# A change to a kernel

A Trainium2 kernel in raw Bass. Each change is traced through the code before it is run; then its result is given, and at the end why.

## The inputs

From the reference program:

~~~python
kernel_name = 'mk_xattn_ffn_d1_seqx_r8_90b915'
~~~

The reference program's inputs, by name, type and shape:

~~~text
x: float32 [2, 512, 128]
ctx_1024: float32 [2, 77, 128]
L0_xattn_Wq: float32 [128, 128]
L0_xattn_bq: float32 [128]
L0_xattn_Wk: float32 [128, 128]
L0_xattn_bk: float32 [128]
L0_xattn_Wv: float32 [128, 128]
L0_xattn_bv: float32 [128]
L0_xattn_Wo: float32 [128, 128]
L0_xattn_bo: float32 [128]
L0_ffn_switch_w: float32 [128, 8]
L0_ffn_switch_b: float32 [8]
L0_ffn_w1: float32 [8, 128, 512]
L0_ffn_b1: float32 [8, 512]
L0_ffn_w2: float32 [8, 512, 128]
L0_ffn_b2: float32 [8, 128]
~~~

## The kernel

This version passes the check below. Parts that the changes do not touch are left out, as marked.

~~~python
from contextlib import ExitStack
import numpy as np
import concourse.bass as bass
from concourse import mybir
P = 128
B, S, D = 2, 512, 128
SK = 77
H, DH = 16, 8
E, F = 8, 512
NTOK = B * S
C = NTOK // P
CB = S // P
G = 4
GD = D // G
HG = H // G
KT = 3
KR = -(-HG * SK // KT)
KC = KT * KR
FC = F // P
NX = C - 1
NT = E + NX
# ... lines 22 to 24 left out
MEAN, RSTD, PROB, TOK = D, D + 1, D + 2, D + 3
ROW = D + 4
# ... lines 27 to 29 left out
KW, KB, QB, IDENT = 0, D, D + G, D + G + 1
KMASK = IDENT + P
KSIGN = KMASK + HG
CTX = KSIGN + 1
NFIRST = CTX + B * SK
QW, VW, OW, RW = 0, D, 2 * D, 3 * D
NSECOND = 3 * D + E
# ... lines 37 to 47 stand in the diff
    t[:, 0:P] = np.eye(P)
    for h in range(HG):
        t[:, P + h] = (p % GD) // DH == h
    t[:, P + HG] = -((p // GD) % 2)
    return t
def constants():
    t = np.zeros((P, NCONST), np.float32)
    p = np.arange(P)
    for k in range(KT):
        for r in range(KR):
            key = k * KR + r
            if key < HG * SK:
# ... lines 60 to 70 stand in the diff
    ALU, ACT, AX = mybir.AluOpType, mybir.ActivationFunctionType, mybir.AxisListType.X
    ctx = ExitStack()
    with ctx:
        def sb(name, shape, dt=F32):
            return ctx.enter_context(nc.sbuf_tensor(name, shape, dt))
        def sem(name):
            return ctx.enter_context(nc.semaphore(name))
        x_sb = sb("x_sb", [P, C, D])
        w1st = sb("w1st", [P, NFIRST])
        w2nd = sb("w2nd", [P, NSECOND])
        cst = sb("cst", [P, NCONST])
        brow = sb("brow", [P, 2 * D + E])
        wkrep = sb("wkrep", [P, G, 4, GD])
        ctxrep = sb("ctxrep", [P, B, KC])
# ... lines 85 to 90 stand in the diff
        warm = sb("warm", [P, 2])
        stats = sb("stats", [P, C, 6])
        ln1 = sb("ln1", [P, C, 2])
        var_eps = sb("var_eps", [P, C])
        rstd1 = sb("rstd1", [P, C])
        xn = sb("xn", [P, C, D])
        xnT = sb("xnT", [P, B, S])
        q_part = sb("q_part", [P, B, 2, S], F32R)
        q_stack = sb("q_stack", [P, B, G, S], F32R)
        kf = sb("kf", [P, G, B * SK])
        kpart = sb("kpart", [P, G, B * SK], F32R)
        kblk = sb("kblk", [P, B, G, KC], F32R)
# ... lines 103 to 105 left out
        rows = sb("rows", [P, C, ROW])
        logit = sb("logit", [P, C, E])
        lmax = sb("lmax", [P, C])
        lsub = sb("lsub", [P, C, E])
        sig = sb("sig", [P, 2, C, E])
        lexp = sb("lexp", [P, C, E])
        lsum = sb("lsum", [P, C])
# ... lines 113 to 128 stand in the diff
        owner_f = sb("owner_f", [1, B, NX])
        owner_s = sb("owner_s", [1, NX])
        owner = sb("owner", [1, NX], I32)
        blank = sb("blank", [P, ROW])
        shared = sb("shared", [P, B * KT * G * S])
        probs = shared[0:KR, :].rearrange("p (b t g s) -> p b t g s", b=B, t=KT, g=G)
        srow, sxn, sxnT, y_sb, o_sb = (
            shared[:, NT * at:NT * (at + n)].rearrange("p (i n) -> p i n", i=NT)
            for at, n in ((0, ROW), (ROW, D), (ROW + D, P), (ROW + D + P, D), (ROW + 2 * D + P, D)))
        hT = shared[:, NT * (ROW + 3 * D + P):NT * (ROW + 3 * D + P) + 3 * F].rearrange("p (i n) -> p i n", i=3)
        w_sb = sb("w_sb", [P, NT, WCOLS])
        b2_sb = sb("b2_sb", [P, NT, D])
        pair = [ctx.enter_context(nc.psum_tensor(f"pair{i}", [P, 2, 512], F32)) for i in range(2)]
        bank = [ctx.enter_context(nc.psum_tensor(f"bank{i}", [P, 512], F32)) for i in range(4)]
        k_ps, v_ps = pair
        xT_ps = [bank[0], bank[1]]
        q_ps = bank[2]
# ... lines 146 to 156 stand in the diff
        h_ps = [pair[1][:, 0, :], pair[1][:, 1, :]]
        t_ps = [bank[0], bank[1]]
        f_ps = [bank[2], bank[3]]
        slots_dram = nc.dram_tensor("slots_dram", (NT * P, ROW), F32).ap()
        x_in = [sem(f"x_in{b}") for b in range(B)]
        first_in, second_in, cst_in, brow_in = sem("first_in"), sem("second_in"), sem("cst_in"), sem("brow_in")
        w_in, wx_in, b2_in = sem("w_in"), sem("wx_in"), sem("b2_in")
# ... lines 164 to 170 stand in the diff
        aggr_ok, rstd_ok, xn_ok, xT_ok, xT_copied = (sem("aggr_ok"), sem("rstd_ok"), sem("xn_ok"),
                                                     sem("xT_ok"), sem("xT_copied"))
        xb_ok = sem("xb_ok")
        k_ok, kpart_ok, kblk_ok, v_ok, v_read, vblk_ok = (sem("k_ok"), sem("kpart_ok"), sem("kblk_ok"),
                                                          sem("v_ok"), sem("v_read"), sem("vblk_ok"))
        q_ok, qhi_ok, qlo_ok, stack_ok = sem("q_ok"), sem("qhi_ok"), sem("qlo_ok"), sem("stack_ok")
        stacked = [sem(f"stacked{i}") for i in range(2)]
        score_ok, prob_ok, att_ok, att_copied = sem("score_ok"), sem("prob_ok"), sem("att_ok"), sem("att_copied")
        y_ok, x1_ok, aggr2_ok, rstd2_ok = sem("y_ok"), sem("x1_ok"), sem("aggr2_ok"), sem("rstd2_ok")
        x1T_ok, x1T_copied, logit_ok, logit_read = sem("x1T_ok"), sem("x1T_copied"), sem("logit_ok"), sem("logit_read")
        lsub_ok, sig_ok, chosen_ok, rank_ok, rank_read = (sem("lsub_ok"), sem("sig_ok"), sem("chosen_ok"),
                                                          sem("rank_ok"), sem("rank_read"))
        slot_ok, owner_ok, prob_row_ok = sem("slot_ok"), sem("owner_ok"), sem("prob_row_ok")
        sxn_ok, sT_ok, sT_copied, h_ok, gelu_ok, f_ok, f_read, o_ok = (
            sem("sxn_ok"), sem("sT_ok"), sem("sT_copied"), sem("h_ok"), sem("gelu_ok"), sem("f_ok"),
            sem("f_read"), sem("o_ok"))
# ... lines 187 to 192 left out
        def _(sp):
            xv = x.rearrange("(c p) d -> p c d", p=P)
            sp.dma_start(x_sb[:, 0:CB, :], xv[:, 0:CB, :]).then_inc(x_in[0], 16)
            sp.dma_start(w2nd[:], w_second).then_inc(second_in, 16)
            sp.dma_start(x_sb[:, CB:C, :], xv[:, CB:C, :]).then_inc(x_in[1], 16)
            sp.dma_start(cst[:], const).then_inc(cst_in, 16)
            sp.dma_start(brow[:], rows_1.to_broadcast([P, 2 * D + E])).then_inc(brow_in, 16)
            sp.wait_ge(blank_ok, 2)
            sp.dma_start(slots_dram.rearrange("(n p) r -> p n r", p=P), blank[:].unsqueeze(1).to_broadcast([P, NT, ROW])
                         ).then_inc(blanked, 16)
            for e in range(0, E, 2):
                sp.dma_start(w_sb[:, e:e + 2, :], weights[e:e + 2].rearrange("e p n -> p e n")).then_inc(w_in, 16)
            sp.dma_start(b2_sb[:, 0:E, :], b2.rearrange("e d -> (e d)").unsqueeze(0).to_broadcast([P, E * D])
                         .rearrange("p (e d) -> p e d", e=E)).then_inc(b2_in, 16)
            sp.wait_ge(sent, 16 * C)
            for i, (a, z) in enumerate(srow_parts):
                sp.dma_start(srow[:, a:z, :], slots_dram[a * P:z * P, :].rearrange("(n p) r -> p n r", p=P)
                             ).then_inc(srow_in[i], 16)
            sp.wait_ge(owner_ok, 1)
            for i in range(NX):
                e = sp.value_load(owner[0:1, i:i + 1], min_val=0, max_val=E - 1)
                sp.dma_start(w_sb[:, E + i, :], weights[bass.ds(e, 1)].rearrange("e p n -> p (e n)")).then_inc(wx_in, 16)
                sp.dma_start(b2_sb[:, E + i, :], b2[bass.ds(e, 1)].to_broadcast([P, D])).then_inc(wx_in, 16)
# ... lines 216 to 221 stand in the diff
            gp.memset(blank[:], 0.0).then_inc(blank_ok, 1)
            pool.wait_ge(blank_ok, 1)
            gp.memset(blank[:, TOK:TOK + 1].bitcast(I32), NTOK).then_inc(blank_ok, 1)
            gp.iota(rows[:, :, TOK:TOK + 1].bitcast(I32).rearrange("p c o -> p (c o)"), pattern=[[P, C]], base=0,
                    channel_multiplier=1).then_inc(tok_ok, 1)
            gp.memset(mean_w[:], 1.0 / D).then_inc(ones_ok, 1)
            gp.memset(kblk[:, :, :, HG * SK:KC].bitcast(F32), 0.0).then_inc(kblk_ok, 1)
            gp.memset(tri_bf[:], 1.0).then_inc(tri_ok, 1)
            for b in range(B):
                cs = slice(b * CB, (b + 1) * CB)
                pool.wait_ge(aggr_ok, b + 1)
                gp.tensor_scalar(var_eps[:, cs], ln1[:, cs, 1], EPS, None, ALU.add).then_inc(pool_step, 1)
                pool.wait_ge(pool_step, b + 1)
                if b == 0:
                    pool.wait_ge(half_ok, 1)
                gp.tensor_tensor(rstd1[:, cs], var_eps[:, cs], half[:, cs], ALU.pow).then_inc(rstd_ok, 1)
# ... lines 238 to 242 left out
            gp.tensor_tensor(bvm[:], cst[0:KR, VMASK:VMASK + KT * P].rearrange("p (t n) -> p t n", t=KT),
                             brow[0:KR, 0:D].unsqueeze(1).to_broadcast([KR, KT, P]), ALU.mult).then_inc(bvm_ok, 1)
            for b in range(B):
                cs = slice(b * CB, (b + 1) * CB)
                pool.wait_ge(xn_ok, (b + 1) * CB)
                gp.tensor_tensor(x_sb[:, cs, :], x_sb[:, cs, :], brow[:, D:2 * D].unsqueeze(1).to_broadcast([P, CB, D]),
                                 ALU.add).then_inc(xb_ok, 1)
            for b in range(B):
                cs = slice(b * CB, (b + 1) * CB)
                pool.wait_ge(aggr2_ok, b + 1)
# ... lines 253 to 263 stand in the diff
            for i in range(NT):
                pool.wait_ge(o_ok, i + 1)
                gp.indirect_dma_start(out, bass.IndirectOffsetOnAxis(ap=srow[:, i, TOK:TOK + 1].bitcast(I32), axis=0),
                                      o_sb[:, i, :], None, bounds_check=NTOK - 1, oob_is_err=False).then_inc(stored, 16)
            pool.wait_ge(stored, 16 * NT)
        @block.vector
# ... lines 270 to 279 stand in the diff
                    v.tensor_scalar(xn[:, c, :], x_sb[:, c, :], ln1[:, c, 0:1], rstd1[:, c:c + 1],
                                    ALU.subtract, ALU.mult).then_inc(xn_ok, 1)
            def moments(b):
                dve.wait_ge(x_in[b], 16)
                for c in range(b * CB, (b + 1) * CB):
                    ins = v.bn_stats(stats[:, c, :], x_sb[:, c, :])
                done(ins)
                for c in range(b * CB, (b + 1) * CB):
                    ins = v.bn_aggr(ln1[:, c, :], stats[:, c, :])
                ins.then_inc(aggr_ok, 1)
            def split_low(b):
                dve.wait_ge(qhi_ok, b + 1)
                v.scalar_tensor_tensor(q_part[:, b, 1, :], q_ps[:], w1st[:, QB:QB + 1], q_part[:, b, 0, :].bitcast(F32),
                                       ALU.add, ALU.subtract).then_inc(qlo_ok, 1)
            def copy_stack(n):
                dve.wait_ge(stack_ok, n + 1)
                v.tensor_copy(q_stack[:, n // G, n % G, :], stack_ps[n % 2][:]).then_inc(stacked[n % 2], 1)
            moments(0)
            dve.wait_ge(first_in, 16)
            dve.wait_ge(sel_zero, 1)
# ... lines 300 to 305 stand in the diff
                                 k_ps[:, :, 0:2 * B * SK].rearrange("p a (g k) -> p a g k", g=2),
                                 w1st[:, KB:KB + G].rearrange("p (a g) -> p a g", a=2).unsqueeze(3)
                                 .to_broadcast([P, 2, 2, B * SK]), ALU.add))
            done(v.tensor_copy(kpart[:], kf[:]))
            flat = "p g k -> p (g k)"
# ... lines 311 to 332 stand in the diff
            dve.wait_ge(bvm_ok, 1)
            for b in range(B):
                v.tensor_tensor(vblk[:, b].rearrange("p t n -> p (t n)"), vtmp[:, b, :],
# ... lines 336 to 360 stand in the diff
                                rows[:, cs, RSTD:RSTD + 1].to_broadcast(bc), ALU.mult).then_inc(logit_read, 1)
                dve.wait_ge(logit_read, b + 1)
                done(v.tensor_tensor(logit[:, cs, :], logit[:, cs, :],
# ... lines 364 to 427 stand in the diff
                                 cst[0:1, TILE_NO:TILE_NO + NX].unsqueeze(1).unsqueeze(3).to_broadcast([1, B, NX, E]), ALU.is_le))
            done(v.tensor_reduce(owner_f[:], cmp_t[:], AX, ALU.add))
            done(v.scalar_tensor_tensor(owner_s[:], owner_f[:, 0, :], E - 0.5, owner_f[:, 0, :], ALU.is_lt, ALU.mult))
            done(v.tensor_tensor(owner_s[:], owner_s[:], owner_f[:, 1, :], ALU.add))
            v.tensor_scalar(owner[:], owner_s[:], float(E - 1), None, ALU.min).then_inc(owner_ok, 1)
            def normalise(i):
# ... lines 434 to 436 left out
                v.tensor_scalar(sxn[:, i, :], srow[:, i, 0:D], srow[:, i, MEAN:MEAN + 1], srow[:, i, RSTD:RSTD + 1],
                                ALU.subtract, ALU.mult).then_inc(sxn_ok, 1)
# ... lines 439 to 441 left out
            def finish(i):
# ... lines 443 to 445 left out
                if i == E:
                    dve.wait_ge(wx_in, 32 * NX)
                v.tensor_tensor(y_sb[:, i, :], f_ps[i % 2][:, 0:D], b2_sb[:, i, :], ALU.add).then_inc(f_read, 1)
                dve.wait_ge(f_read, i + 1)
                v.scalar_tensor_tensor(o_sb[:, i, :], y_sb[:, i, :], srow[:, i, PROB:PROB + 1], srow[:, i, 0:D],
                                       ALU.mult, ALU.add).then_inc(o_ok, 1)
# ... lines 452 to 463 left out
        def _(act):
            a = nc.scalar
            act.dma_start(w1st[:], w_first).then_inc(first_in, 16)
            act.wait_ge(half_ok, 1)
# ... lines 468 to 471 left out
            for b in range(B):
                a.copy(ctxrep[:, b, 0:HG * SK].rearrange("p (h k) -> p h k", h=HG),
                       w1st[:, CTX + b * SK:CTX + (b + 1) * SK].unsqueeze(1).to_broadcast([P, HG, SK])).then_inc(ctxrep_ok, 1)
            def copy_xT(b):
                act.wait_ge(xT_ok, b + 1)
                a.copy(xnT[:, b, :], xT_ps[b][:]).then_inc(xT_copied, 1)
            def split_high(b):
                act.wait_ge(q_ok, b + 1)
                a.activation(q_part[:, b, 0, :], q_ps[:], ACT.Identity, bias=w1st[:, QB:QB + 1]).then_inc(qhi_ok, 1)
            def copy_stack(n):
                act.wait_ge(stack_ok, n + 1)
                a.copy(q_stack[:, n // G, n % G, :], stack_ps[n % 2][:]).then_inc(stacked[n % 2], 1)
            def sigmoid(n):
                b, t, pr = units[n]
                act.wait_ge(score_ok, n + 1)
                a.activation(probs[:, b, t, 2 * pr:2 * pr + 2, :], pair[n % 2][0:KR, :, :], ACT.Sigmoid,
                             scale=float(DH) ** -0.5).then_inc(prob_ok, 1)
            def copy_attention(b):
                act.wait_ge(att_ok, b + 1)
                for c in range(CB):
# ... lines 492 to 499 stand in the diff
                act.wait_ge(lsub_ok, b + 1)
                for k, sign in enumerate((1.0, -1.0)):
# ... lines 502 to 512 stand in the diff
                if n == 0:
                    copy_stack(ACT_STACKS[1])
                if n == 1:
                    copy_xT(1)
                if n == 2:
# ... lines 518 to 527 stand in the diff
            for i in range(NT):
                act.wait_ge(h_ok, i + 1)
                if i >= 3:
                    act.wait_ge(f_ok, i - 2)
                if i == E:
                    act.wait_ge(wx_in, 32 * NX)
# ... lines 534 to 537 left out
        def _(pe):
            mm, tr = nc.tensor.matmul, nc.tensor.transpose
            ident = w1st[:, IDENT:IDENT + P]
            ones_bf = tri_bf[:, P:2 * P]
# ... lines 542 to 545 left out
            def transpose_x(b):
                for c in range(CB):
                    pe.wait_ge(xn_ok, b * CB + c + 1)
                    ins = tr(xT_ps[b][:, c * P:(c + 1) * P], xn[:, b * CB + c, :], ident)
                ins.then_inc(xT_ok, 1)
            def project_q(b):
                pe.wait_ge(xT_copied, b + 1)
                pe.wait_ge(second_in, 16)
                if b:
                    pe.wait_ge(qlo_ok, b)
                mm(q_ps[:], w2nd[:, QW:QW + D], xnT[:, b, :], start=True, stop=True).then_inc(q_ok, 1)
            def stack_q(n):
# ... lines 558 to 564 left out
                for k in range(2):
                    ins = mm(stack_ps[n % 2][:], sel[:, k, g].rearrange("p r d -> p (r d)"), q_part[:, b, k, :],
                             start=(k == 0), stop=(k == 1))
                ins.then_inc(stack_ok, 1)
            def score(n):
                b, t, pr = units[n]
                if n == 0:
                    pe.wait_ge(kblk_ok, 1 + HG)
                if b and units[n - 1][0] == 0:
                    pe.wait_ge(kblk_ok, 1 + HG * B)
# ... lines 575 to 579 left out
                for j in range(2):
                    g = 2 * pr + j
                    all_stacked(b * G + g)
                    ins = mm(pair[n % 2][0:KR, j, :], kblk[:, b, g, t * KR:(t + 1) * KR], q_stack[:, b, g, :],
                             start=True, stop=True)
                ins.then_inc(score_ok, 1)
            def attend(b, t):
# ... lines 587 to 590 left out
                for g in range(G):
                    ins = mm(att_ps[b][g * GD:(g + 1) * GD, :], vblk[:, b, t, g * GD:(g + 1) * GD],
                             probs[:, b, t, g, :], start=(t == 0), stop=(t == KT - 1))
                if t == KT - 1:
                    ins.then_inc(att_ok, 1)
            def project_out(b, cs):
                for c in cs:
# ... lines 598 to 609 stand in the diff
                pe.wait_ge(logit_read, 1)
            def score_held():
                pe.wait_ge(prob_ok, len(units))
            def transpose_x1(b, cs):
                for c in cs:
# ... lines 615 to 622 stand in the diff
                    tr(x1T_ps[b][c], rows[:, n, 0:D], ident).then_inc(x1T_ok, 1)
            def router(b, cs):
                for c in cs:
                    n = b * CB + c
                    if c == 0:
                        pe.wait_ge(rw_ok, 1)
# ... lines 629 to 641 stand in the diff
                acc = rank_bank[b]
                mm(acc[:, 0:w], tri_bf[:, 0:P], ch[:, at:at + w], start=True, stop=False, skip_group_check=True)
                for s in range(1, CB):
                    mm(acc[:, s * E:w], ones_bf, ch[:, at:at + w - s * E], start=False, stop=False, skip_group_check=True)
                if b:
# ... lines 647 to 664 stand in the diff
                             start=True, stop=True)
                return ins
# ... lines 667 to 676 stand in the diff
            stack_q(2)
            stack_q(3)
            score(1)
            transpose_x(1)
            score(2)
            project_q(1)
# ... lines 683 to 693 left out
            attend(0, 2)
            score(8)
            score(9)
            project_out(0, every)
            attend(1, 0)
# ... lines 699 to 709 stand in the diff
                if step:
                    router(1, [step - 1])
            rank(1)
            def transpose_slots(i):
                pe.wait_ge(sxn_ok, i + 1)
# ... lines 715 to 717 left out
            def up(i):
# ... lines 719 to 721 left out
                if i == E:
                    pe.wait_ge(wx_in, 32 * NX)
                if i >= 2:
                    pe.wait_ge(gelu_ok, FC * (i - 1))
                for k in range(FC):
                    ins = mm(h_ps[i % 2][:, k * P:(k + 1) * P], w_sb[:, i, W1 + k * P:W1 + (k + 1) * P], sxnT[:, i, :],
                             start=True, stop=True)
                ins.then_inc(h_ok, 1)
            def down(i):
                if i >= 2:
                    pe.wait_ge(f_read, i - 1)
                for k in range(FC):
                    pe.wait_ge(gelu_ok, FC * i + k + 1)
# ... lines 735 to 740 stand in the diff
                up(i)
                if i + AHEAD < NT:
                    transpose_slots(i + AHEAD)
                if i >= 1:
                    down(i - 1)
            down(NT - 1)
def kernel(x, ctx_1024, L0_xattn_Wq, L0_xattn_bq, L0_xattn_Wk, L0_xattn_bk, L0_xattn_Wv, L0_xattn_bv, L0_xattn_Wo,
# ... lines 748 to 750 left out
    a = np.asarray
    cat = np.concatenate
# ... lines 753 to 771 left out
~~~

## The check

Each version is built for the chip and then run in the instruction-level simulator with its race detector on. The run must end, and the outputs must be finite and agree with the reference within bounds. A version can fail by a data race, a semaphore race, a deadlock, NaN or inf, wrong values, a read of memory that it has not written, or a refusal by the build. The simulator fills memory that was never written with NaN and refuses most reads of bytes that still belong to an earlier tile. The race detector takes semaphore waits and drains, with what follows from them, as order. Queue order serves between TensorE's matmuls and transposes, except in the row-tile case below; on another engine it does not order a compute instruction's write after an earlier compute instruction's read, whatever the distance. It also counts as data races, when nothing orders them, two engines on one PSUM bank and 32-partition quadrant, reads included; two matmuls from different row tiles of one tiling mode into one bank and quadrant; and two Pool instructions in which different Q7 cores both read or both write the same 16 partitions, the cores being counted from each operand's start partition. A wait on an engine's compute instruction covers its earlier compute instructions. Most reads of SBUF or PSUM bytes last written under another tensor's name are refused, padding included.

## Change 1, to the kernel above

~~~diff
--- before.py
+++ after.py
@@ -37,11 +37,12 @@
 VMASK = 0
 DESC = VMASK + KT * P
 TRI = DESC + E
-THRESH = TRI + E * E
-JUMP = THRESH + NX
+JUMP = TRI + E * E
 BASE = JUMP + E
 TILE_NO = BASE + E
 NCONST = TILE_NO + NX
+TILES_PER = (1 - 2.0 ** -12) / P
+ROUND = 1.5 * 2.0 ** 23
 def first_constants():
     p = np.arange(P)
     t = np.zeros((P, P + HG + 1), np.float32)
@@ -60,11 +61,10 @@
                 t[r, VMASK + k * P:VMASK + (k + 1) * P] = (p % GD) // DH == key // SK
     e = np.arange(E)
     t[:, DESC:DESC + E] = E - e
-    t[:, TRI:TRI + E * E] = (e[None, :] < e[:, None]).reshape(-1)
-    t[:, THRESH:THRESH + NX] = P * (1 + np.arange(NX))
+    t[:, TRI:TRI + E * E] = P * (e[None, :] < e[:, None]).reshape(-1)
     t[:, JUMP:JUMP + E] = (E - 1) * P - P * e
     t[:, BASE:BASE + E] = P * e
-    t[:, TILE_NO:TILE_NO + NX] = np.arange(NX)
+    t[:, TILE_NO:TILE_NO + NX] = P * np.arange(NX)
     return t
 def build_program(nc, x, w_first, w_second, rows_1, const, weights, b2, out):
     F32, F32R, BF16, I32 = mybir.dt.float32, mybir.dt.float32r, mybir.dt.bfloat16, mybir.dt.int32
@@ -85,6 +85,7 @@
         bvm = sb("bvm", [KR, KT, P])
         sel = sb("sel", [P, 2, G, 4, GD], F32R)
         tri_bf = sb("tri_bf", [P, 2 * P], BF16)
+        heat = sb("heat", [P, 512], BF16)
         mean_w = sb("mean_w", [P, P])
         rw_c = sb("rw_c", [P, E])
         half = sb("half", [P, C])
@@ -113,16 +114,17 @@
         eq = sb("eq", [P, C, E])
         first = sb("first", [P, C])
         chosen = sb("chosen", [P, C, E], BF16)
-        over = sb("over", [P, E, NX])
+        rounded = sb("rounded", [P, B, E])
         extra = sb("extra", [P, B, E])
         before = sb("before", [P, E, E])
         opened = sb("opened", [P, B, E])
         total = sb("total", [P, 1])
         jump = sb("jump", [P, B, E])
         thresh1 = sb("thresh1", [P, E])
+        round1 = sb("round1", [P, E])
+        adjust = sb("adjust", [P, E])
         slot8 = sb("slot8", [P, C, E])
         late = sb("late", [P, CB, E])
-        slotf = sb("slotf", [P, C])
         slot = sb("slot", [P, C], I32)
         upto = sb("upto", [1, B, E])
         cmp_t = sb("cmp_t", [1, B, NX, E])
@@ -146,11 +148,11 @@
         stack_ps = [bank[0], bank[3]]
         att_ps = [bank[1], bank[2]]
         y_ps = [[bank[0][:, c * D:(c + 1) * D] for c in range(CB)],
-                [t[:, 0:D] for t in (bank[0], bank[3], bank[1], pair[0][:, 0, :])]]
+                [t[:, 0:D] for t in (bank[3], bank[1], pair[0][:, 0, :], pair[0][:, 1, :])]]
         x1T_ps = [[bank[3][:, c * P:(c + 1) * P] for c in range(CB)],
-                  [t[:, 0:P] for t in (pair[0][:, 1, :], pair[1][:, 0, :], pair[1][:, 1, :], bank[0])]]
-        logit_ps = [bank[1], bank[3]]
-        rank_bank = [bank[0], bank[1]]
+                  [t[:, 0:P] for t in (pair[1][:, 0, :], pair[1][:, 1, :], bank[3], bank[1])]]
+        logit_ps = [bank[1], bank[2]]
+        rank_bank = [bank[0], pair[0][:, 0, :]]
         rank_ps = [t[:, 0:CB * E].rearrange("p (c e) -> p c e", c=CB) for t in rank_bank]
         count_ps = [t[:, CB * E:CB * E + E] for t in rank_bank]
         mean_ps = pair[1][:, 1, KT * P:KT * P + E]
@@ -164,7 +166,8 @@
         blank_ok, blanked, sent, stored = sem("blank_ok"), sem("blanked"), sem("sent"), sem("stored")
         srow_in = [sem(f"srow_in{i}") for i in range(3)]
         pool_step, dve_step = sem("pool_step"), sem("dve_step")
-        half_ok, ones_ok, sel_zero, tok_ok = sem("half_ok"), sem("ones_ok"), sem("sel_zero"), sem("tok_ok")
+        half_ok, heat_ok, ones_ok, sel_zero, tok_ok = (sem("half_ok"), sem("heat_ok"), sem("ones_ok"), sem("sel_zero"),
+                                                       sem("tok_ok"))
         wkrep_ok, ctxrep_ok, bvm_ok, tri_ok, sel_ok = (sem("wkrep_ok"), sem("ctxrep_ok"), sem("bvm_ok"),
                                                        sem("tri_ok"), sem("sel_ok"))
         rw_ok = sem("rw_ok")
@@ -216,6 +219,7 @@
         @block.gpsimd
         def _(pool):
             gp = nc.gpsimd
+            gp.memset(heat[:], -0.5).then_inc(heat_ok, 1)
             gp.memset(half[:], -0.5).then_inc(half_ok, 1)
             gp.memset(ctxrep[:, :, HG * SK:KC], 0.0).then_inc(ctxrep_ok, 1)
             gp.memset(sel[:].bitcast(F32), 0.0).then_inc(sel_zero, 1)
@@ -253,11 +257,12 @@
                 gp.tensor_scalar(var_eps[:, cs], rows[:, cs, RSTD], EPS, None, ALU.add).then_inc(pool_step, 1)
                 pool.wait_ge(pool_step, B + b + 1)
                 gp.tensor_tensor(rows[:, cs, RSTD], var_eps[:, cs], half[:, cs], ALU.pow).then_inc(rstd2_ok, 1)
-                if b == 0:
-                    pool.wait_ge(blanked, 16)
-                    pool.wait_ge(tok_ok, 1)
+            pool.wait_ge(blanked, 16)
+            pool.wait_ge(tok_ok, 1)
+            for b in range(B):
+                pool.wait_ge(rstd2_ok, b + 1)
+                pool.wait_ge(prob_row_ok, b + 1)
                 pool.wait_ge(slot_ok, b + 1)
-                pool.wait_ge(prob_row_ok, b + 1)
                 for c in range(b * CB, (b + 1) * CB):
                     gp.indirect_dma_start(slots_dram, bass.IndirectOffsetOnAxis(ap=slot[:, c:c + 1], axis=0),
                                           rows[:, c, :], None, bounds_check=NT * P - 1, oob_is_err=False).then_inc(sent, 16)
@@ -270,10 +275,14 @@
         def _(dve):
             v = nc.vector
             steps = [0]
-            def done(ins):
+            def note(ins):
                 steps[0] += 1
                 ins.then_inc(dve_step, 1)
-                dve.wait_ge(dve_step, steps[0])
+                return steps[0]
+            def need(step):
+                dve.wait_ge(dve_step, step)
+            def done(ins):
+                need(note(ins))
             def normalise_first(b):
                 dve.wait_ge(rstd_ok, b + 1)
                 for c in range(b * CB, (b + 1) * CB):
@@ -300,6 +309,7 @@
             idg = w1st[:, IDENT:IDENT + P].rearrange("p (g d) -> p g d", g=G).unsqueeze(2).to_broadcast([P, G, 2, GD])
             v.tensor_copy(sel[:, 0, :, 0:2, :], idg).then_inc(sel_ok, 1)
             v.tensor_copy(sel[:, 1, :, 2:4, :], idg).then_inc(sel_ok, 1)
+            moments(1)
             normalise_first(0)
             dve.wait_ge(k_ok, 1)
             done(v.tensor_tensor(kf[:].rearrange("p (a g) k -> p a g k", a=2),
@@ -311,22 +321,24 @@
             v.scalar_tensor_tensor(kpart[:].rearrange(flat), kpart[:].bitcast(F32).rearrange(flat),
                                    w1st[:, KSIGN:KSIGN + 1], kf[:].rearrange(flat),
                                    ALU.mult, ALU.add).then_inc(kpart_ok, 1)
+            kb = kpart[:].rearrange("p g (b k) -> p b g k", b=B).bitcast(F32)
+            def mask_keys(b):
+                dve.wait_ge(kpart_ok, 1)
+                for h in range(HG):
+                    v.tensor_scalar(kblk[:, b, :, h * SK:(h + 1) * SK], kb[:, b], w1st[:, KMASK + h:KMASK + h + 1], None,
+                                    ALU.mult).then_inc(kblk_ok, 1)
+            mask_keys(0)
             split_low(0)
-            moments(1)
             dve.wait_ge(v_ok, 1)
             dve.wait_ge(cst_in, 16)
             for b in range(B):
                 v.tensor_tensor(vtmp[:, b, :], v_ps[0:KR, b, 0:KT * P], cst[0:KR, VMASK:VMASK + KT * P], ALU.mult
                                 ).then_inc(v_read, 1)
+            copy_stack(1)
             v.tensor_tensor(rw_c[:], w2nd[:, RW:RW + E], mean_ps, ALU.subtract).then_inc(rw_ok, 1)
-            copy_stack(1)
             normalise_first(1)
             copy_stack(3)
-            kb = kpart[:].rearrange("p g (b k) -> p b g k", b=B).bitcast(F32)
-            dve.wait_ge(kpart_ok, 1)
-            for h in range(HG):
-                v.tensor_scalar(kblk[:, 1, :, h * SK:(h + 1) * SK], kb[:, 1], w1st[:, KMASK + h:KMASK + h + 1], None,
-                                ALU.mult).then_inc(kblk_ok, 1)
+            mask_keys(1)
             split_low(1)
             copy_stack(4)
             dve.wait_ge(v_read, B)
@@ -336,25 +348,22 @@
                                 bvm[:].rearrange("p t n -> p (t n)"), ALU.add).then_inc(vblk_ok, 1)
             for n in range(G + 1, 2 * G):
                 copy_stack(n)
-            def residual(b):
-                for step in range(CB + 1):
-                    n = b * CB + step
-                    if step < CB:
-                        dve.wait_ge(y_ok, n + 1 if b else CB)
-                        if step == 0:
-                            dve.wait_ge(xb_ok, b + 1)
-                        v.tensor_tensor(rows[:, n, 0:D], y_ps[b][step], x_sb[:, n, :], ALU.add).then_inc(x1_ok, 1)
-                    if step:
-                        dve.wait_ge(x1_ok, n)
-                        ins = v.bn_stats(stats[:, n - 1, :], rows[:, n - 1, 0:D])
-                done(ins)
-                for c in range(CB):
-                    n = b * CB + c
+            def add_residual(n):
+                dve.wait_ge(y_ok, max(n + 1, CB))
+                if n % CB == 0:
+                    dve.wait_ge(xb_ok, n // CB + 1)
+                v.tensor_tensor(rows[:, n, 0:D], y_ps[n // CB][n % CB], x_sb[:, n, :], ALU.add).then_inc(x1_ok, 1)
+            def x1_stats(n):
+                dve.wait_ge(x1_ok, n + 1)
+                return v.bn_stats(stats[:, n, :], rows[:, n, 0:D])
+            def x1_moments(b):
+                for n in range(b * CB, (b + 1) * CB):
                     ins = v.bn_aggr(rows[:, n, MEAN:RSTD + 1], stats[:, n, :])
                 ins.then_inc(aggr2_ok, 1)
+            bc = [P, CB, E]
+            rows_of = [slice(b * CB, (b + 1) * CB) for b in range(B)]
             def choose(b):
-                cs = slice(b * CB, (b + 1) * CB)
-                bc = [P, CB, E]
+                cs = rows_of[b]
                 dve.wait_ge(logit_ok, CB * (b + 1))
                 dve.wait_ge(rstd2_ok, b + 1)
                 v.tensor_tensor(logit[:, cs, :], logit_ps[b][:, 0:CB * E].rearrange("p (c e) -> p c e", c=CB),
@@ -364,64 +373,124 @@
                                      brow[:, 2 * D:2 * D + E].unsqueeze(1).to_broadcast(bc), ALU.add))
                 done(v.tensor_reduce(lmax[:, cs], logit[:, cs, :], AX, ALU.max))
                 big = lmax[:, cs].unsqueeze(2).to_broadcast(bc)
-                done(v.tensor_tensor(eq[:, cs, :], logit[:, cs, :], big, ALU.is_equal))
+                is_big = note(v.tensor_tensor(eq[:, cs, :], logit[:, cs, :], big, ALU.is_equal))
+                v.tensor_tensor(lsub[:, cs, :], logit[:, cs, :], big, ALU.subtract).then_inc(lsub_ok, 1)
+                need(is_big)
                 done(v.tensor_tensor(eq[:, cs, :], eq[:, cs, :], cst[:, DESC:DESC + E].unsqueeze(1).to_broadcast(bc), ALU.mult))
                 done(v.tensor_reduce(first[:, cs], eq[:, cs, :], AX, ALU.max))
                 v.tensor_tensor(chosen[:, cs, :], eq[:, cs, :], first[:, cs].unsqueeze(2).to_broadcast(bc),
                                 ALU.is_equal).then_inc(chosen_ok, 1)
-                v.tensor_tensor(lsub[:, cs, :], logit[:, cs, :], big, ALU.subtract).then_inc(lsub_ok, 1)
-            def probability(b):
-                cs = slice(b * CB, (b + 1) * CB)
+            def prob_reciprocal(b):
                 dve.wait_ge(sig_ok, 2 * (b + 1))
-                done(v.reciprocal(lexp[:, cs, :], sig[:, 1, cs, :]))
-                done(v.tensor_tensor(lexp[:, cs, :], lexp[:, cs, :], sig[:, 0, cs, :], ALU.mult))
-                done(v.tensor_reduce(lsum[:, cs], lexp[:, cs, :], AX, ALU.add))
-                v.reciprocal(rows[:, cs, PROB], lsum[:, cs]).then_inc(prob_row_ok, 1)
-            def open_tiles(b):
-                dve.wait_ge(rank_ok, b + 1)
-                done(v.tensor_tensor(over[:], count_ps[b].unsqueeze(2).to_broadcast([P, E, NX]),
-                                     cst[:, THRESH:THRESH + NX].unsqueeze(1).to_broadcast([P, E, NX]), ALU.is_gt))
-                done(v.tensor_reduce(extra[:, b, :], over[:], AX, ALU.add))
-                if b:
-                    done(v.tensor_tensor(extra[:, 1, :], extra[:, 1, :], extra[:, 0, :], ALU.subtract))
-                done(v.tensor_tensor(before[:], extra[:, b, :].unsqueeze(1).to_broadcast([P, E, E]),
-                                     cst[:, TRI:TRI + E * E].rearrange("p (e f) -> p e f", e=E), ALU.mult))
-                done(v.tensor_reduce(opened[:, b, :], before[:], AX, ALU.add))
-            base4 = cst[:, BASE:BASE + E].unsqueeze(1).to_broadcast([P, CB, E])
-            def give_slots(b):
-                cs = slice(b * CB, (b + 1) * CB)
-                bc = [P, CB, E]
-                s8 = slot8[:, cs, :]
-                done(v.scalar_tensor_tensor(s8, rank_ps[b], P - 0.5, jump[:, 0, :].unsqueeze(1).to_broadcast(bc),
-                                            ALU.is_gt, ALU.mult))
-                if b:
-                    done(v.tensor_tensor(late[:], rank_ps[b], thresh1[:].unsqueeze(1).to_broadcast(bc), ALU.is_gt))
-                    done(v.tensor_tensor(late[:], late[:], jump[:, 1, :].unsqueeze(1).to_broadcast(bc), ALU.mult))
-                    done(v.tensor_tensor(s8, s8, late[:], ALU.add))
-                v.tensor_tensor(s8, s8, rank_ps[b], ALU.add).then_inc(rank_read, 1)
-                dve.wait_ge(rank_read, b + 1)
-                done(v.tensor_tensor(s8, s8, base4, ALU.add))
-                done(v.tensor_tensor(s8, s8, chosen[:, cs, :], ALU.mult))
-                done(v.tensor_reduce(slotf[:, cs], s8, AX, ALU.add))
-                v.tensor_copy(slot[:, cs], slotf[:, cs]).then_inc(slot_ok, 1)
-            residual(0)
+                return note(v.reciprocal(lexp[:, rows_of[b], :], sig[:, 1, rows_of[b], :]))
+            def prob_exp(b):
+                cs = rows_of[b]
+                return note(v.tensor_tensor(lexp[:, cs, :], lexp[:, cs, :], sig[:, 0, cs, :], ALU.mult))
+            def prob_sum(b):
+                return note(v.tensor_reduce(lsum[:, rows_of[b]], lexp[:, rows_of[b], :], AX, ALU.add))
+            def prob_store(b):
+                v.reciprocal(rows[:, rows_of[b], PROB], lsum[:, rows_of[b]]).then_inc(prob_row_ok, 1)
+            def tiles_before(b):
+                return note(v.scalar_tensor_tensor(
+                    before[:], rounded[:, b, :].unsqueeze(1).to_broadcast([P, E, E]), ROUND,
+                    cst[:, TRI:TRI + E * E].rearrange("p (e f) -> p e f", e=E), ALU.subtract, ALU.mult))
+            def sum_before(b):
+                return note(v.tensor_reduce(opened[:, b, :], before[:], AX, ALU.add))
+            def in_slots(b):
+                return note(v.tensor_scalar(extra[:, b, :], rounded[:, b, :], ROUND, float(P), ALU.subtract, ALU.mult))
+            def store_slots(b, s8):
+                with nc.allow_low_precision(reason="slot numbers are whole and small"):
+                    v.tensor_reduce(slot[:, rows_of[b]], s8, AX, ALU.add).then_inc(slot_ok, 1)
+            base4 = cst[:, BASE:BASE + E].unsqueeze(1).to_broadcast(bc)
+            for n in range(CB):
+                add_residual(n)
+                if n:
+                    x1_stats(n - 1)
+            done(x1_stats(CB - 1))
+            x1_moments(0)
+            for c in range(CB):
+                dve.wait_ge(x1T_ok, CB)
+                v.tensor_copy(xnT[:, 0, c * P:(c + 1) * P], x1T_ps[0][c]).then_inc(x1T_copied, 1)
             choose(0)
-            open_tiles(0)
-            done(v.scalar_tensor_tensor(jump[:, 0, :], opened[:, 0, :], float(P), cst[:, JUMP:JUMP + E], ALU.mult, ALU.add))
-            give_slots(0)
-            probability(0)
-            v.tensor_tensor(upto[:, 0, :], opened[0:1, 0, :], extra[0:1, 0, :], ALU.add)
-            done(v.tensor_tensor(total[:], opened[:, 0, E - 1:E], extra[:, 0, E - 1:E], ALU.add))
-            done(v.tensor_tensor(opened[:, 0, :], opened[:, 0, :], extra[:, 0, :], ALU.add))
-            v.tensor_scalar(thresh1[:], extra[:, 0, :], float(P), P - 0.5, ALU.mult, ALU.add)
-            done(v.tensor_scalar(opened[:, 0, :], opened[:, 0, :], total[:], -1.0, ALU.subtract, ALU.mult))
-            residual(1)
+            s8 = slot8[:, rows_of[0], :]
+            n = CB
+            add_residual(n)
+            add_residual(n + 1)
+            x1_stats(n)
+            step = prob_reciprocal(0)
+            add_residual(n + 2)
+            need(step)
+            step = prob_exp(0)
+            x1_stats(n + 1)
+            add_residual(n + 3)
+            need(step)
+            step = prob_sum(0)
+            x1_stats(n + 2)
+            last_stats = note(x1_stats(n + 3))
+            need(step)
+            prob_store(0)
+            need(last_stats)
+            x1_moments(1)
+            dve.wait_ge(rank_ok, 1)
+            done(v.tensor_scalar(rounded[:, 0, :], count_ps[0], TILES_PER, ROUND, ALU.mult, ALU.add))
+            step = tiles_before(0)
+            based = note(v.tensor_tensor(s8, rank_ps[0], base4, ALU.add))
+            need(step)
+            step = sum_before(0)
+            v.scalar_tensor_tensor(late[:], rank_ps[0], P - 0.5, chosen[:, rows_of[0], :], ALU.is_gt, ALU.mult
+                                   ).then_inc(rank_read, 1)
+            need(step)
+            step = note(v.tensor_tensor(jump[:, 0, :], opened[:, 0, :], cst[:, JUMP:JUMP + E], ALU.add))
+            s_ok = note(v.tensor_tensor(s8, s8, chosen[:, rows_of[0], :], ALU.mult))
+            dve.wait_ge(rank_read, 1)
+            need(step)
+            step = note(v.tensor_tensor(late[:], late[:], jump[:, 0, :].unsqueeze(1).to_broadcast(bc), ALU.mult))
+            extra_ok = in_slots(0)
+            need(step)
+            step = note(v.tensor_tensor(s8, s8, late[:], ALU.add))
+            need(extra_ok)
+            v.tensor_scalar(thresh1[:], extra[:, 0, :], P - 0.5, None, ALU.add)
+            need(step)
+            store_slots(0, s8)
+            note(v.tensor_tensor(total[:], opened[:, 0, E - 1:E], extra[:, 0, E - 1:E], ALU.add))
+            note(v.tensor_tensor(adjust[:], opened[:, 0, :], extra[:, 0, :], ALU.add))
+            step = note(v.tensor_scalar(round1[:], extra[:, 0, :], -1.0 / P, ROUND, ALU.mult, ALU.add))
+            need(step)
+            v.tensor_copy(upto[:, 0, :], adjust[0:1, :])
+            step = note(v.tensor_scalar(opened[:, 0, :], adjust[:], total[:], -1.0, ALU.subtract, ALU.mult))
             choose(1)
-            open_tiles(1)
-            done(v.tensor_tensor(jump[:, 1, :], opened[:, 1, :], opened[:, 0, :], ALU.add))
-            done(v.tensor_scalar(jump[:, 1, :], jump[:, 1, :], float(P), None, ALU.mult))
-            give_slots(1)
-            probability(1)
+            cs = rows_of[1]
+            s8 = slot8[:, cs, :]
+            need(prob_reciprocal(1))
+            exp_ok = prob_exp(1)
+            dve.wait_ge(rank_ok, 2)
+            step = note(v.scalar_tensor_tensor(rounded[:, 1, :], count_ps[1], TILES_PER, round1[:], ALU.mult, ALU.add))
+            is_late = note(v.tensor_tensor(late[:], rank_ps[1], thresh1[:].unsqueeze(1).to_broadcast(bc), ALU.is_gt))
+            need(step)
+            step = tiles_before(1)
+            s_ok = note(v.scalar_tensor_tensor(s8, rank_ps[1], P - 0.5, jump[:, 0, :].unsqueeze(1).to_broadcast(bc),
+                                               ALU.is_gt, ALU.mult))
+            need(step)
+            step = sum_before(1)
+            need(s_ok)
+            s_ok = note(v.tensor_tensor(s8, s8, rank_ps[1], ALU.add))
+            need(step)
+            step = note(v.tensor_tensor(jump[:, 1, :], opened[:, 1, :], opened[:, 0, :], ALU.add))
+            is_late = note(v.tensor_tensor(late[:], late[:], chosen[:, cs, :], ALU.mult))
+            need(s_ok)
+            s_ok = note(v.tensor_tensor(s8, s8, base4, ALU.add))
+            need(is_late)
+            step = note(v.tensor_tensor(late[:], late[:], jump[:, 1, :].unsqueeze(1).to_broadcast(bc), ALU.mult))
+            need(s_ok)
+            s_ok = note(v.tensor_tensor(s8, s8, chosen[:, cs, :], ALU.mult))
+            sum_ok = prob_sum(1)
+            need(s_ok)
+            step = note(v.tensor_tensor(s8, s8, late[:], ALU.add))
+            need(sum_ok)
+            prob_store(1)
+            need(step)
+            store_slots(1, s8)
+            need(in_slots(1))
             done(v.tensor_tensor(upto[:, 1, :], opened[0:1, 1, :], extra[0:1, 1, :], ALU.add))
             done(v.tensor_scalar(upto[:, 1, :], upto[:, 1, :], total[0:1, :], None, ALU.add))
             done(v.tensor_tensor(cmp_t[:], upto[:].unsqueeze(2).to_broadcast([1, B, NX, E]),
@@ -492,8 +561,7 @@
                     a.copy(attT[:, b, c * P:(c + 1) * P], att_ps[b][:, c * P:(c + 1) * P]).then_inc(att_copied, 1)
             def copy_x1T(b):
                 for c in range(CB):
-                    n = b * CB + c
-                    act.wait_ge(x1T_ok, n + 1 if b else CB)
+                    act.wait_ge(x1T_ok, b * CB + c + 1)
                     a.copy(xnT[:, b, c * P:(c + 1) * P], x1T_ps[b][c]).then_inc(x1T_copied, 1)
             def router_sigmoids(b):
                 cs = slice(b * CB, (b + 1) * CB)
@@ -502,11 +570,6 @@
                     a.activation(sig[:, k, cs, :], lsub[:, cs, :], ACT.Sigmoid, scale=sign).then_inc(sig_ok, 1)
             copy_xT(0)
             split_high(0)
-            kb = kpart[:].rearrange("p g (b k) -> p b g k", b=B).bitcast(F32)
-            act.wait_ge(kpart_ok, 1)
-            for h in range(HG):
-                a.activation(kblk[:, 0, :, h * SK:(h + 1) * SK], kb[:, 0], ACT.Copy,
-                             scale=w1st[:, KMASK + h:KMASK + h + 1]).then_inc(kblk_ok, 1)
             copy_stack(ACT_STACKS[0])
             for n in range(len(units)):
                 sigmoid(n)
@@ -518,10 +581,8 @@
                     split_high(1)
                 if n == 7:
                     copy_attention(0)
-                if n == 9:
-                    copy_x1T(0)
+            copy_attention(1)
             router_sigmoids(0)
-            copy_attention(1)
             copy_x1T(1)
             router_sigmoids(1)
             a.activation(warm[:, 1:2], half[:, 0:1], ACT.Gelu_apprx_tanh)
@@ -598,12 +659,10 @@
                     if b == 0:
                         all_stacked(2 * G - 1)
                     else:
-                        (rank_held, x1T_held, logit_held, score_held)[c]()
+                        (x1T_held, logit_held, score_held, score_held)[c]()
                     pe.wait_ge(att_copied, b * CB + c + 1)
                     mm(y_ps[b][c], attT[:, b, c * P:(c + 1) * P], w2nd[:, OW:OW + D], start=True, stop=True
                        ).then_inc(y_ok, 1)
-            def rank_held():
-                pe.wait_ge(rank_read, 1)
             def x1T_held():
                 pe.wait_ge(x1T_copied, CB)
             def logit_held():
@@ -615,8 +674,8 @@
                     n = b * CB + c
                     if b:
                         score_held()
-                        if c == 3:
-                            pe.wait_ge(x1_ok, CB + 1)
+                        if c >= 2:
+                            pe.wait_ge(x1_ok, CB + c - 1)
                     else:
                         all_stacked(2 * G - 1)
                     pe.wait_ge(x1_ok, n + 1)
@@ -629,13 +688,14 @@
                         if b == 0:
                             pe.wait_ge(att_copied, CB)
                         else:
-                            pe.wait_ge(x1_ok, CB + 2)
+                            pe.wait_ge(att_copied, 2 * CB)
                     pe.wait_ge(x1T_copied, n + 1)
                     mm(logit_ps[b][:, c * E:(c + 1) * E], xnT[:, b, c * P:(c + 1) * P], rw_c[:], start=True, stop=True
                        ).then_inc(logit_ok, 1)
             def rank(b):
                 pe.wait_ge(chosen_ok, b + 1)
                 pe.wait_ge(tri_ok, 2)
+                pe.wait_ge(heat_ok, 1)
                 pe.wait_ge(x1_ok, CB * (b + 1))
                 ch = chosen[:].rearrange("p c e -> p (c e)")
                 at, w = b * CB * E, CB * E
@@ -647,18 +707,23 @@
                     for c in range(CB):
                         mm(rank_ps[b], ones_bf, chosen[:, c, :].unsqueeze(1).to_broadcast([P, CB, E]), start=False,
                            stop=False, skip_group_check=True)
+                mm(count_ps[b], ones_bf, heat[:, 0:E], start=False, stop=False, skip_group_check=True)
                 for c in range((b + 1) * CB):
                     ins = mm(count_ps[b], ones_bf, chosen[:, c, :], start=False, stop=(c == (b + 1) * CB - 1),
                              skip_group_check=True)
                 ins.then_inc(rank_ok, 1)
+            def keep_warm(bank_free, n):
+                for _ in range(n):
+                    mm(bank_free, heat[:, 0:P], heat[:], start=True, stop=True)
             every = range(CB)
+            pe.wait_ge(heat_ok, 1)
+            keep_warm(q_ps[:], 9)
             pe.wait_ge(first_in, 16)
             pe.wait_ge(wkrep_ok, 1)
             for g in range(G):
                 ins = mm(k_ps[:, g // 2, (g % 2) * B * SK:(g % 2 + 1) * B * SK], wkrep[:, g].rearrange("p r d -> p (r d)"),
                          w1st[:, CTX:CTX + B * SK], start=True, stop=True)
             ins.then_inc(k_ok, 1)
-            transpose_x(0)
             def project_v(b):
                 for t in range(KT):
                     ins = mm(v_ps[0:KR, b, t * P:(t + 1) * P], ctxrep[:, b, t * KR:(t + 1) * KR], w2nd[:, VW:VW + D],
@@ -667,10 +732,11 @@
             pe.wait_ge(ctxrep_ok, B + 1)
             pe.wait_ge(second_in, 16)
             project_v(0)
-            project_q(0)
+            transpose_x(0)
             project_v(1)
             pe.wait_ge(ones_ok, 1)
             mm(mean_ps, mean_w[:], w2nd[:, RW:RW + E], start=True, stop=True).then_inc(v_ok, 1)
+            project_q(0)
             stack_q(0)
             stack_q(1)
             score(0)
@@ -699,11 +765,11 @@
             score(10)
             transpose_x1(0, every)
             score(11)
+            router(0, every)
             attend(1, 1)
-            router(0, every)
-            rank(0)
             attend(1, 2)
             project_out(1, every)
+            rank(0)
             for step in range(CB + 1):
                 if step < CB:
                     transpose_x1(1, [step])
@@ -735,6 +801,9 @@
                     ins = mm(f_ps[i % 2][:, 0:D], hT[:, i % 3, k * P:(k + 1) * P], w_sb[:, i, W2 + k * D:W2 + (k + 1) * D],
                              start=(k == 0), stop=(k == FC - 1))
                 ins.then_inc(f_ok, 1)
+            pe.wait_ge(sent, 16 * (C - 2))
+            pe.wait_ge(rank_read, 1)
+            keep_warm(bank[0][:], 9)
             for i in range(AHEAD):
                 transpose_slots(i)
             for i in range(NT):
~~~

### Trace

1. Hunks in order.
- Constants: THRESH goes, TRI and TILE_NO are scaled by P, TILES_PER and ROUND are added.
- Buffers: `heat`, `rounded`, `round1`, `adjust` added; `over`, `slotf` dropped.
- Banks: y_ps[1], x1T_ps[1], logit_ps[1] and rank_bank[1] move.
- `heat_ok` and a Pool memset of `heat` are added.
- Pool sends its slots after both rstd2 halves.
- DVE: `note`/`need`, earlier `moments(1)`, key masks for both batches, residual, choose and slot code interleaved.
- ACT: key mask and `copy_x1T(0)` removed, `copy_attention(1)` earlier.
- PE: waits rewritten, `heat` matmul in `rank`, `keep_warm` twice, reordered calls, a wait on `sent`.

2. Arithmetic. Does the rounding give the old tile count? `mm(count_ps[b], ones_bf, heat[:, 0:E], ...)` adds 128 * -0.5 = -64. Count 0 gives just above -0.5, so 0; 128 gives just under 0.5, so 0; 129 gives about 0.508, so 1; 1024 gives 7.498, so 7. ROUND has an fp32 ulp of 1. For b=1, `round1` is ROUND minus the first half's tiles, so `rounded` holds the new ones. TRI, thresholds, upto and TILE_NO are all in slots now. Closed by `cst[:, TRI...]... ALU.subtract, ALU.mult`.

3. PSUM bits in `rank`. The first matmul of each bank has start=True and clears the whole bank's bits. The count columns' first matmul then finds clear bits and overwrites, as the Trainium skill's PSUM page states. Closes.

4. New banks, batch 1. project_out c=0 writes bank3 after x1T_copied 4; c=1 writes bank1 after logit_read 1; c=2 and 3 write pair0 after all prob_ok. transpose c=2 rewrites bank3 after x1_ok 5, c=3 bank1 after x1_ok 6: `pe.wait_ge(x1_ok, CB + c - 1)`. logit_ps[1] is bank2, free after att_copied 8. rank(0) uses bank0 after x1_ok 4, rank(1) uses pair0 half 0 after x1_ok 8. Each reader is covered.

5. DVE copy of x1T batch 0: all four tiles lie in bank3, and `dve.wait_ge(x1T_ok, CB)` waits for all four transposes. ACT copies batch 1 from four different banks. x1T_copied counts 1 to 4 from DVE; ACT's increments follow x1T_ok 5, which PE reaches after x1T_held saw 4. No mixing.

6. kblk_ok now gets 1 from Pool, 4 from DVE, then 4 from DVE. Could score(0)'s wait for 5 be met by batch 1? `mask_keys(1)` follows `copy_stack(3)`, which needs stack_ok 4. PE issues stack_q(3) after score(0). So no.

7. `copy_stack(1)` now precedes `rw_c`, which reads mean_ps in pair1. Can score(1) overwrite it? Not if `score` waits for `rw_ok` in its left-out lines, since `rw_c` increments it once it has read mean_ps. Those lines are left out, so this is only likely; nothing printed shows a fault.

8. DVE slot chain, batch 0. `based` writes s8; `need(step)` on sum_before, which is later, covers it before s8 is multiplied. late is written with rank_read and waited on. `opened[:, 0]` is rewritten after need on round1, later than its readers total and adjust. Batch 1: `is_late` and `jump[:, 1]` are covered by `need(is_late)`, s8 by successive `need(s_ok)`, `before` by waits on sum_before(0). Write-after-read on late across batches is covered by the need before `store_slots(0, s8)`. Sound.

9. Probability chain: each stage is behind `need`, with residual work between. x1_stats rewrites `stats` read by the first bn_aggr; `normalise_first(1)` waited for rstd_ok 2, which follows those aggregates. Closes.

10. Deadlock. Pool now waits aggr2_ok 2 before sending. DVE reaches x1_moments(1) after y_ok 8, which needs logit_read 1 (inside choose(0)) and x1T_copied 4 (before it). ACT does copy_attention(1) before router_sigmoids(0); PE's attend(1, 2) does not need those sigmoids. The new second-half wait `rank_read, 1` is met in the first slot chain. No printed wait needs rank_read 2. No cycle.

11. Operands. Pool memsets bf16 SBUF, legal. `store_slots` reduces fp32 into an int32 tile under `allow_low_precision`; values stay below 2^24. Every DVE instruction has at most one PSUM tensor input. SBUF growth is about 1 KiB net.

12. First keep_warm writes bank2 (q_ps) after heat_ok, before any user; project_q(0) follows in PE order. Second writes bank0 after rank_read 1; the last DVE reads of rank_ps[0] and count_ps[0] are that STT or earlier ones. No data race.

13. The second warm-up's other wait: `pe.wait_ge(sent, 16 * (C - 2))`, that is 96. Who raises `sent`? Eight indirect DMAs, `.then_inc(sent, 16)`, 4 for b=0 and 4 for b=1. Between the four of one batch Pool waits for nothing, and before the b=1 batch it waits on rstd2_ok, prob_row_ok and slot_ok, none of which covers completion of earlier sends. So up to 8 are in flight on one semaphore, and 128 is the total.

14. Can 96 be met by different increments? The Trainium skill's DMA page says each DMA's 16 engines finish independently, that nothing orders DMAs across engines, and that two DMAs in flight on one semaphore let an intermediate wait pass on the later one's increments. DMAs 1 to 6 in full give 96, but so do 12 engines of each of the 8. No printed line makes DMAs 7 and 8 wait for the first six.

15. Does it matter that nothing reads data under this wait? PE only uses it to time the warm-up; bank0 is guarded by rank_read. The semaphore check concerns the wait itself, not the bytes. Other printed waits on multi-DMA semaphores take the total: `sp.wait_ge(sent, 16 * C)`, `stored, 16 * NT`, `wx_in, 32 * NX`; srow parts and x halves have a semaphore each. This one stops short by two. It stands.

16. Weighing. Data order, bank sharing, arithmetic and waits for progress close. The partial wait on `sent` is the one place where a wait's meeting set is not fixed, and the ambiguity is in the program on every schedule. It comes late, after both router halves, with no earlier fault found. A checker that takes one Pool queue's DMAs as completing in order would let it pass, which leaves some doubt. The forecast is a semaphore race at `pe.wait_ge(sent, 16 * (C - 2))`.

Verdict before the run: it fails with a semaphore race (chance of passing: 23 in 100).

### Result

The version failed with a semaphore race.

~~~text
SemaphoreRace: PE (I-1149) waits for semaphore $111 sent >= 96, which can be met by Pool (I-248) (incremented it to 16), Pool (I-251) (incremented it to 32), Pool (I-254) (incremented it to 48), Pool (I-257) (incremented it to 64), Pool (I-263) (incremented it to 80), Pool (I-266) (incremented it to 96) and also by Pool (I-254) (incremented it to 48), Pool (I-257) (incremented it to 64), Pool (I-263) (incremented it to 80), Pool (I-266) (incremented it to 96), Pool (I-269) (incremented it to 112), Pool (I-272) (incremented it to 128): on hardware the wait may pass after either.
~~~

## Trying a fix

Steps 13 and 14 found this. The message's PE (I-1149) is `pe.wait_ge(sent, 16 * (C - 2))`: 96 of 128. Its second set leaves out I-248 and I-251. The repair counts all eight sends; `16 * C` leaves none over and still times the warm-up by the sends.

~~~diff
--- before.py
+++ after.py
@@ -802,5 +802,5 @@
                              start=(k == 0), stop=(k == FC - 1))
                 ins.then_inc(f_ok, 1)
-            pe.wait_ge(sent, 16 * (C - 2))
+            pe.wait_ge(sent, 16 * C)
             pe.wait_ge(rank_read, 1)
             keep_warm(bank[0][:], 9)
~~~

With 128 as the count, every increment of `sent` is needed, as in SP's own wait, so only one set can meet it. All eight sends depend on `rank(1)` at the latest, which PE issues before this wait, so no cycle arises. The second warm-up starts later, but bank0 is still guarded by `rank_read`. The remaining risk is a data race in the interleaved DVE code or a left-out line that the first message hid. Chance of passing: 88 in 100.

The patched version passed the check.

The run confirms that a wait for all eight sends' total passes the check with the rest of the change in place; the patched version was not run on a chip. The patch cures the ambiguity. It gives up the chance to start `keep_warm(bank[0][:], 9)` before all eight sends complete, so PE and SP now wait for the same count. No other printed wait asks for part of a total that several DMAs in flight raise.

## Why change 1 failed

The deciding rule comes from the message: a wait must not be open to being met by different sets of increments. An increment that the wait does not count is safe when it is ordered after the wait or after the increments that the wait counts, and sends 7 and 8 are ordered after neither. The Trainium skill's DMA page gives its ground, as step 14 says. Before the change the only printed wait on `sent` was `sp.wait_ge(sent, 16 * C)`, which takes the total, so nothing had to order the sends among themselves.

On a chip (not run) the wait could pass early. In the printed code it only times `keep_warm(bank[0][:], 9)`, whose bank is guarded by `rank_read`, and SP still waits for all 128 before reading `slots_dram`. So no wrong data follows from this wait: only the checker objects.

The trace in hindsight. The right cause was reached, in steps 13 and 14, and the message confirms it. Step 15 also holds: the wait guards no data. The result settles step 16's doubt about a checker that trusts one queue's completion order. Step 7 rested on left-out lines of `score`, as it said. The patched version keeps the lines that steps 2 to 12 closed, and its pass agrees with their findings of no fault.

To carry over. When a new wait asks for part of a semaphore's total, find the increments that it does not count. If one of them, such as that of another DMA in flight, is ordered neither after the wait nor after the counted increments, add that order, wait for the full total, or give the group waited for its own semaphore and wait for that one's total.
